# A change to a kernel

A Trainium2 kernel in Tile for eight cores. Each change is traced through the code before it is run; then its result is given, and at the end why.

## The inputs

From the reference program:

~~~python
kernel_name = 'mk_adj_preln_d1_adj_r2_febfc6'
_drawn_inputs = setup_float32
def setup_float32(seed: int=0):
    np.random.seed(seed)
    _w = jnp.asarray
    def _rec_inputs():
        import jax
        import jax.numpy as jnp
        _gk = jax.random.key(0)
        x = -0.0005207 + 1.001 * jax.random.normal(jax.random.fold_in(_gk, 1), (4096, 128), jnp.float32)
        _w = (1.0 + jnp.arange(4096, dtype=jnp.float32)) ** (-0.5)
        _w = _w / _w.mean()
        _pij = jnp.clip(0.000976562 * _w[:, None] * _w[None, :], 0.0, 1.0)
        _a = jax.random.uniform(jax.random.fold_in(_gk, 2), (4096, 4096)) < _pij
        _a = jnp.logical_or(_a, jnp.eye(4096, dtype=bool))
        _af = _a.astype(jnp.float32)
        adj = _af
        return (x, adj)
    x, adj = _rec_inputs()
    def _L0_gnn_setup():
        import jax, jax.numpy as jnp
        import numpy as np
        EPS = 1e-08
        NEG = -10000000000.0
        def _l2norm(v):
            n = jnp.sqrt(jnp.sum(v * v, axis=-1, keepdims=True))
            return v / jnp.maximum(n, EPS)
        key = jax.random.key(0)
        k1, k2, k3 = jax.random.split(key, 3)
        N, M, D = (4096, 4096, 128)
        x = jax.random.normal(k1, (N, D), dtype=jnp.float32)
        y = jax.random.normal(k2, (M, D), dtype=jnp.float32)
        adj = (jax.random.uniform(k3, (N, M)) < 0.02).astype(jnp.float32)
        adj = adj.at[jnp.arange(N), jnp.arange(N) % M].set(1.0)
        return {'x': x, 'y': y, 'adj': adj}
    _L0_gnn_all = _L0_gnn_setup()
    _L0_gnn_in = {k: v for k, v in _L0_gnn_all.items() if k in ('y',)}
    del _L0_gnn_all
    return {'x': x, 'adj': adj, 'L0_gnn_y': _L0_gnn_in['y']}
def setup_float32(seed=0):
    import zlib
    import numpy as np
    out = dict(_drawn_inputs(seed))
    spreads = {}
    factors = {}
    for name, (base, spread) in spreads.items():
        noise = np.random.default_rng([zlib.crc32(name.encode()), seed]).standard_normal(out[name].shape)
        drawn = base * np.exp(spread * noise) if base else spread * noise
        out[name] = jnp.asarray(drawn.astype(out[name].dtype))
    for name, factor in factors.items():
        out[name] = (out[name] * factor).astype(out[name].dtype)
    return out
def setup_inputs():
    return {k: jnp.asarray(v).astype(jnp.bfloat16) for k, v in setup_float32(0).items()}
~~~

## The kernel

This version passes the check below.

~~~python
import math
from concourse import mybir
from concourse.libnrt import PhysicalAddress, get_dma_mask_from_physical, logical_to_physical_core_id
from concourse.masks import make_identity
BF = mybir.dt.bfloat16
F32 = mybir.dt.float32
ALU = mybir.AluOpType
ACTF = mybir.ActivationFunctionType
N, D, R = 4096, 128, 8
Q = N // R
J = Q // 128
T = N // 128
NY = 4
TY = T // NY
NA = 8
TA = T // NA
GROUPS = (((0, 2), (2, 2), (4, 4)), ((0, 2), (2, 2), (4, 4)))
LAST = 3
TINY = 2.0 ** -60
def input_shard_spec():
    return {
        "x": (("core_a", "core_b", "hbm"), None),
        "adj": (("core_a", "core_b", "hbm"), None),
    }
def kernel(tc, ins, outs):
    nc = tc.nc
    with (
        tc.sbuf_pool(name="const", bufs=1) as cp,
        tc.sbuf_pool(name="work", bufs=10) as wp,
        tc.psum_pool(name="ps_acc", bufs=1) as pacc,
        tc.psum_pool(name="ps_s", bufs=3) as pss,
        tc.psum_pool(name="ps_m", bufs=2) as psm,
    ):
        with tc.manual_schedule():
            body(tc, nc, ins["x"], ins["adj"], ins["L0_gnn_y"], outs[0], cp, wp, pacc, pss, psm)
def body(tc, nc, x, adj, y, out, cp, wp, pacc, pss, psm):
    x_sb = cp.tile([128, J, D], BF, name="x_sb")
    kT = [cp.tile([128, 1, TY * 128], BF, name=f"kT{c}") for c in range(NY)]
    adjT = [cp.tile([128, TA, Q], BF, name=f"adjT{c}") for c in range(NA)]
    yb = [cp.tile([128, TY, D + 1], BF, name=f"yb{c}") for c in range(NY)]
    nc.sync.dma_start(out=x_sb[:].rearrange("p (h i) d -> p h i d", h=2),
                      in_=x[:, :].rearrange("(h p i) d -> p h i d", h=2, p=128))
    for c in range(NY):
        nc.sync.dma_start_transpose(out=kT[c][:], in_=y[c * TY * 128:(c + 1) * TY * 128, :])
    for a in range(NA):
        nc.sync.dma_start_transpose(out=adjT[a][:], in_=adj[:, a * TA * 128:(a + 1) * TA * 128])
    nc.scalar.preload_act_table_set("natural_log_exp_and_others")
    zeros = cp.tile([128, Q], BF, name="zeros")
    nc.vector.memset(zeros[:], 0.0)
    every = [[cp.tile([128, n, 2, D], BF, name=f"every{h}{k}") for k, (_, n) in enumerate(GROUPS[h])] for h in range(2)]
    mine = [e[0][:, 0] for e in every]
    for e in every[0]:
        nc.vector.memset(e[:], 0.0)
    ident = cp.tile([128, 128], BF, name="ident")
    make_identity(nc, ident[:])
    ones = cp.tile([128, 1], BF, name="ones")
    nc.gpsimd.memset(ones[:], 1.0)
    mean_w = cp.tile([128, 128], BF, name="mean_w")
    nc.gpsimd.memset(mean_w[:], TINY / N)
    fall = cp.tile([128, D + 1], BF, name="fall")
    nc.gpsimd.memset(fall[:, D:D + 1], 2.0 * TINY)
    ln_half = cp.tile([128, 1], F32, name="ln_half")
    nc.gpsimd.memset(ln_half[:], -math.log(2.0))
    half = cp.tile([128, TY], F32, name="half")
    nc.gpsimd.memset(half[:], -0.5)
    for c in range(NY):
        nc.gpsimd.memset(yb[c][:, :, D:D + 1], 2.0)
    for e in every[1]:
        nc.gpsimd.memset(e[:], 0.0)
    st = cp.tile([128, J, 6], F32, name="st")
    mv = cp.tile([128, J, 2], F32, name="mv")
    veps = cp.tile([128, J], F32, name="veps")
    vs = cp.tile([128, J], F32, name="vs")
    ss = cp.tile([128, J], F32, name="ss")
    lnq = cp.tile([128, J], F32, name="lnq")
    rq = cp.tile([128, J], F32, name="rq")
    rstd = cp.tile([128, J], F32, name="rstd")
    cc = cp.tile([128, J, D], BF, name="cc")
    cs = cp.tile([128, J, D], BF, name="cs")
    qn = cp.tile([128, J, D], BF, name="qn")
    qT = cp.tile([128, 2, 128, 2], BF, name="qT")
    sq = [cp.tile([128, TY * 128], BF, name=f"sq{c}") for c in range(NY)]
    misc = pacc.tile([128, 512], F32, name="misc")
    ssk, ymb = misc[:, 0:T], misc[:, 128:128 + D]
    ssm = cp.tile([128, T], F32, name="ssm")
    rk = cp.tile([128, T], F32, name="rk")
    banks = [pacc.tile([128, 512], F32, name=f"acc{h}") for h in range(2)]
    accA, accB = (b[:, 0:2 * (D + 1)].rearrange("p (i d) -> p i d", i=2) for b in banks)
    acc = [accA[:, 0], accA[:, 1], accB[:, 0], accB[:, 1]]
    base = cp.tile([128, J, D], F32, name="base")
    ysum = cp.tile([128, TA, D], F32, name="ysum")
    ysumb = cp.tile([128, TA, D], BF, name="ysumb")
    z = cp.tile([128, J], F32, name="z")
    zd = cp.tile([128, J, 128], BF, name="zd")
    r = cp.tile([128, J], F32, name="r")
    yps, ss_, es, ps_ = {}, {}, {}, {}
    def warm(n):
        w = pss.tile([128, Q], F32, name="s_ps", tag="s")
        for _ in range(n):
            nc.tensor.matmul(w[:], zeros[:, 0:128], zeros[:], start=True, stop=True)
    def square(c, eng, lo=0, hi=TY):
        s = slice(lo * 128, hi * 128)
        eng.tensor_mul(sq[c][:, s], kT[c][:, 0, s], kT[c][:, 0, s])
    def key_sums(c, lo=0, hi=TY):
        for u in range(lo, hi):
            t = c * TY + u
            nc.tensor.matmul(ssk[:, t:t + 1], sq[c][:, u * 128:(u + 1) * 128], ones[:], start=True, stop=True)
    def key_norms(c, lo=0, hi=TY):
        s = slice(c * TY + lo, c * TY + hi)
        nc.vector.tensor_scalar(ssm[:, s], ssk[:, s], 1e-16, 1.0 / 65536.0, ALU.max, ALU.mult)
        nc.gpsimd.tensor_tensor(rk[:, s], ssm[:, s], half[:, 0:hi - lo], ALU.pow)
    def y_transpose(c, lo=0, hi=TY):
        if lo == 0 and c < 2:
            yps[c] = psm.tile([128, TY, 128], BF, name="yps", tag="m")
        elif lo == 0:
            yps[c] = banks[c - 2][:].bitcast(BF).rearrange("p (u d) -> p u d", u=TY)
        for u in range(lo, hi):
            nc.tensor.transpose(yps[c][:, u, :], kT[c][:, 0, u * 128:(u + 1) * 128], ident[:])
    def y_evac(c):
        nc.vector.tensor_copy(yb[c][:, :, 0:D], yps[c][:, :, :])
    def sum_y(c, i):
        v = yb[c][:, i * TA:(i + 1) * TA, 0:D]
        if c == 0 and i == 0:
            nc.gpsimd.tensor_copy(ysum[:], v)
        else:
            nc.gpsimd.tensor_add(ysumb[:] if c == NY - 1 and i else ysum[:], ysum[:], v)
    warm(8)
    for h in range(2):
        for j in (2 * h, 2 * h + 1):
            nc.vector.bn_stats(st[:, j, :], x_sb[:, j, :])
        for j in (2 * h, 2 * h + 1):
            nc.vector.bn_aggr(mv[:, j, :], st[:, j, :])
        for j in (2 * h, 2 * h + 1):
            nc.vector.tensor_scalar(cc[:, j, :], x_sb[:, j, :], mv[:, j, 0:1], 0.0, ALU.subtract, ALU.max)
            if j < 3:
                nc.scalar.activation(cs[:, j, :], cc[:, j, :], ACTF.Square, accum_out=ss[:, j:j + 1])
    nc.vector.tensor_scalar(vs[:], mv[:, :, 1], 1e-5, 1e-16, ALU.add, ALU.mult)
    nc.vector.scalar_tensor_tensor(cs[:, 3, :], cc[:, 3, :], 1.0, cc[:, 3, :], ALU.mult, ALU.mult, accum_out=ss[:, 3:4])
    h0 = TY // 2
    square(0, nc.gpsimd, 0, h0)
    nc.vector.tensor_max(ss[:], ss[:], vs[:])
    nc.scalar.activation(lnq[:], ss[:], ACTF.Ln, scale=65536.0)
    nc.scalar.activation(rq[:], lnq[:], ACTF.Exp, scale=-0.5)
    nc.vector.tensor_scalar_add(veps[:], mv[:, :, 1], 1e-5)
    square(0, nc.vector, h0, TY)
    y_transpose(0)
    key_sums(0, 0, h0)
    key_norms(0, 0, h0)
    y_transpose(1)
    warm(2)
    qps = [pss.tile([128, 2 * J, 128], BF, name="qps", tag="s") for _ in range(2)]
    nc.scalar.activation(qn[:, 1, :], cc[:, 1, :], ACTF.Copy, scale=rq[:, 1:2])
    for j in (0, 2, 3):
        nc.vector.tensor_scalar(qn[:, j, :], cc[:, j, :], rq[:, j:j + 1], None, ALU.mult)
    square(1, nc.vector, 0, h0)
    for j in range(J):
        nc.tensor.transpose(qps[j // 2][:, j % 2, :], qn[:, j, :], ident[:])
    nc.scalar.activation(qT[:, 0].rearrange("d p i -> d i p"), qps[0][:, 0:2], ACTF.Copy)
    nc.vector.tensor_copy(qT[:, 1], qps[1][:, 0:2].rearrange("d i p -> d p i"))
    key_sums(0, h0, TY)
    key_norms(0, h0, TY)
    square(1, nc.vector, h0, TY)
    y_transpose(2, 0, h0)
    nc.scalar.activation(rstd[:], veps[:], ACTF.Ln)
    nc.scalar.activation(rstd[:], rstd[:], ACTF.Exp, scale=-0.5, bias=ln_half[:])
    qTf = qT[:].rearrange("d h p i -> d (h p i)")
    def scores(t):
        pool, tag = (psm, "m") if t >= 4 and (t - 4) % 5 in (0, 4) else (pss, "s")
        s_ps = pool.tile([128, Q], F32, name="s_ps", tag=tag)
        u = t % TY
        nc.tensor.matmul(s_ps[:], kT[t // TY][:, 0, u * 128:(u + 1) * 128], qTf, start=True, stop=True)
        ss_[t] = s_ps
        es[t] = wp.tile([128, Q], BF, name="e")
        ps_[t] = wp.tile([128, 2, 128, 2], BF, name="p")
    def exps(t, h=None):
        q = slice(0, Q) if h is None else slice(h * 256, h * 256 + 256)
        nc.scalar.activation(es[t][:, q], ss_[t][:, q], ACTF.Exp, scale=rk[:, t:t + 1])
    def mask(t, h=None):
        q = slice(0, Q) if h is None else slice(h * 256, h * 256 + 256)
        nc.vector.tensor_mul(ps_[t][:].rearrange("k h p i -> k (h p i)")[:, q], es[t][:, q], adjT[t // TA][:, t % TA, q])
    def pv(t, hs=(0, 1)):
        for h in hs:
            for i in range(2):
                nc.tensor.matmul(acc[2 * h + i], ps_[t][:, h, :, i], yb[t // TY][:, t % TY, :],
                                 start=(t == 0 and i == 0), stop=(t == T - 1), skip_group_check=True)
    def residual(j):
        nc.vector.scalar_tensor_tensor(base[:, j, :], cc[:, j, :], rstd[:, j:j + 1], x_sb[:, j, :], ALU.mult, ALU.add)
    def empty_rows():
        for h, a in enumerate((accA, accB)):
            nc.vector.tensor_scalar(z[:, 2 * h:2 * h + 2], a[:, :, D], 1e-6, None, ALU.is_lt)
    def finish(j):
        nc.vector.scalar_tensor_tensor(mine[j // 2][:, j % 2], acc[j][:, 0:D], r[:, j:j + 1], base[:, j, :], ALU.mult, ALU.add)
    def step(t):
        scores(t)
        if t < T - LAST:
            exps(t)
    es[0] = wp.tile([128, Q], BF, name="e")
    ps_[0] = wp.tile([128, 2, 128, 2], BF, name="p")
    s0 = [pss.tile([128, Q], F32, name="s_ps", tag="s") for _ in range(2)]
    for h in range(2):
        nc.tensor.matmul(s0[h][:, 0:256], kT[0][:, 0, 0:128], qTf[:, h * 256:h * 256 + 256], start=True, stop=True)
        nc.scalar.activation(es[0][:, h * 256:h * 256 + 256], s0[h][:, 0:256], ACTF.Exp, scale=rk[:, 0:1])
    step(1)
    y_transpose(2, h0, TY)
    key_sums(1)
    step(2)
    step(3)
    y_transpose(3)
    y_evac(0)
    key_norms(1)
    y_evac(2)
    y_evac(3)
    sum_y(0, 0)
    sum_y(0, 1)
    done = 0
    ahead = 3
    for t in range(T - LAST):
        while ahead < min(T - 1, t + (4 if t < 3 else 5)):
            ahead += 1
            step(ahead)
        mask(t)
        if t == 1:
            y_evac(1)
        if t == 4:
            square(2, nc.vector)
        if t == 7:
            key_sums(2)
            key_norms(2)
            sum_y(1, 0)
            sum_y(1, 1)
        if t == 8:
            square(3, nc.vector)
        if t == 11:
            key_sums(3)
            key_norms(3)
            for c in (2, 3):
                for i in range(TY // TA):
                    sum_y(c, i)
        while done < t - (3 if t < 10 else 2 if t < 20 else 1) + 1:
            pv(done)
            done += 1
            if done == 16:
                empty_rows()
        if 12 <= t < 12 + J:
            residual(t - 12)
        if 20 <= t < 20 + J:
            nc.vector.tensor_scalar_mul(zd[:, t - 20, :], ident[:], z[:, t - 20:t - 19])
        if t == 26:
            for i in range(TA):
                nc.tensor.matmul(ymb, mean_w[:], ysumb[:, i], start=(i == 0), stop=(i == TA - 1))
        if t == 28:
            nc.vector.tensor_copy(fall[:, 0:D], ymb)
    for t in range(done, T - LAST):
        pv(t)
    def fallback(j):
        nc.tensor.matmul(acc[j], zd[:, j, :], fall[:], start=False, stop=False, skip_group_check=True)
    o = out[:, :].rearrange("(r h p i) d -> h p r i d", p=128, h=2, i=2)
    with tc.collective(replica_groups=[list(range(R))], shared_outs=[e[:] for ev in every for e in ev], sems=sum(map(len, GROUPS)),
                       alternate_barrier_sems=True) as cc_:
        for h in range(2):
            for t in range(T - LAST, T):
                exps(t, h)
        fallback(0)
        fallback(1)
        for t in range(T - LAST, T):
            mask(t, 0)
            pv(t, (0,))
        mask(T - 3, 1)
        nc.vector.reciprocal(r[:, 0:2], accA[:, :, D])
        mask(T - 2, 1)
        finish(0)
        mask(T - 1, 1)
        finish(1)
        fallback(2)
        fallback(3)
        for t in range(T - LAST, T):
            pv(t, (1,))
        nc.vector.reciprocal(r[:, 2:4], accB[:, :, D])
        finish(2)
        finish(3)
        for arm in tc.SwitchCoreId([mybir.EngineType.Pool, mybir.EngineType.SP], n=256):
            rank = arm.logical % R
            chip = [logical_to_physical_core_id(arm.logical - rank + i, arm.node_id_4, trn_type="TRN2") for i in range(R)]
            masks = [get_dma_mask_from_physical(p, chip[0]) for p in chip]
            sems = iter(cc_.sems)
            pieces = [(every[h][k], *g, next(sems)) for h in range(2) for k, g in enumerate(GROUPS[h])]
            if rank:
                to = PhysicalAddress.from_phys(chip[0])
                for h in range(2):
                    for e, first, n, sem in pieces[h * len(GROUPS[0]):][:len(GROUPS[h])]:
                        if first <= rank < first + n:
                            for i in range(2):
                                cc_.remote_dma(e[:, rank - first, i], mine[h][:, i], remote_sem=sem, pid=to.pnc, routing_id=to.rid,
                                               dma_engine_mask=masks[rank])
            else:
                cc_.wait_entry_barrier(synchronizes=[e[:, int(not first):] for e, first, *_ in pieces])
                for e, first, n, sem in pieces:
                    lo = int(not first)
                    cc_.wait_inc(sem, 2 * sum(m.bit_count() for m in masks[first + lo:first + n]), acquire=[e[:, lo:]])
                for h in range(2):
                    for e, first, n, sem in pieces[h * len(GROUPS[0]):][:len(GROUPS[h])]:
                        nc.sync.dma_start(out=o[h][:, first:first + n], in_=e[:])
~~~

## The check

Each version is built for the chip and then run in the instruction-level simulator with its race detector on. The run must end, and the outputs must be finite and agree with the reference within bounds. A version can fail by a data race, a semaphore race, a deadlock, NaN or inf, wrong values, a read of memory that it has not written, or a refusal by the build. The simulator fills memory that was never written with NaN and refuses most reads of bytes that still belong to an earlier tile. Tile gives a tile its slot at its first write; tiles of one tag take their slots in the order in which the code first writes them, while other ready work may be reordered; a deadlock over slots is found when the kernel is built.

## Change 1, to the kernel above

~~~diff
--- before.py
+++ after.py
@@ -15,7 +15,7 @@
 NA = 8
 TA = T // NA
 GROUPS = (((0, 2), (2, 2), (4, 4)), ((0, 2), (2, 2), (4, 4)))
-LAST = 3
+LAST = 4
 TINY = 2.0 ** -60
 def input_shard_spec():
     return {
@@ -80,8 +80,11 @@
     qn = cp.tile([128, J, D], BF, name="qn")
     qT = cp.tile([128, 2, 128, 2], BF, name="qT")
     sq = [cp.tile([128, TY * 128], BF, name=f"sq{c}") for c in range(NY)]
+    kn = cp.tile([128, LAST, D], BF, name="kn")
+    knT = cp.tile([128, LAST * 128], BF, name="knT")
     misc = pacc.tile([128, 512], F32, name="misc")
     ssk, ymb = misc[:, 0:T], misc[:, 128:128 + D]
+    kn_ps = misc[:, 256:512].bitcast(BF)
     ssm = cp.tile([128, T], F32, name="ssm")
     rk = cp.tile([128, T], F32, name="rk")
     banks = [pacc.tile([128, 512], F32, name=f"acc{h}") for h in range(2)]
@@ -168,13 +171,14 @@
         pool, tag = (psm, "m") if t >= 4 and (t - 4) % 5 in (0, 4) else (pss, "s")
         s_ps = pool.tile([128, Q], F32, name="s_ps", tag=tag)
         u = t % TY
-        nc.tensor.matmul(s_ps[:], kT[t // TY][:, 0, u * 128:(u + 1) * 128], qTf, start=True, stop=True)
+        keys = kT[t // TY][:, 0, u * 128:(u + 1) * 128] if t < T - LAST else knT[:, (t - T + LAST) * 128:(t - T + LAST + 1) * 128]
+        nc.tensor.matmul(s_ps[:], keys, qTf, start=True, stop=True)
         ss_[t] = s_ps
         es[t] = wp.tile([128, Q], BF, name="e")
         ps_[t] = wp.tile([128, 2, 128, 2], BF, name="p")
     def exps(t, h=None):
         q = slice(0, Q) if h is None else slice(h * 256, h * 256 + 256)
-        nc.scalar.activation(es[t][:, q], ss_[t][:, q], ACTF.Exp, scale=rk[:, t:t + 1])
+        nc.scalar.activation(es[t][:, q], ss_[t][:, q], ACTF.Exp, scale=rk[:, t:t + 1] if t < T - LAST else 1.0)
     def mask(t, h=None):
         q = slice(0, Q) if h is None else slice(h * 256, h * 256 + 256)
         nc.vector.tensor_mul(ps_[t][:].rearrange("k h p i -> k (h p i)")[:, q], es[t][:, q], adjT[t // TA][:, t % TA, q])
@@ -233,6 +237,7 @@
         if t == 11:
             key_sums(3)
             key_norms(3)
+            nc.gpsimd.tensor_mul(kn[:], yb[3][:, TY - LAST:, 0:D], rk[:, T - LAST:].unsqueeze(2).broadcast_to([128, LAST, D]))
             for c in (2, 3):
                 for i in range(TY // TA):
                     sum_y(c, i)
@@ -241,6 +246,11 @@
             done += 1
             if done == 16:
                 empty_rows()
+        if t == 17:
+            for u in range(LAST):
+                nc.tensor.transpose(kn_ps[:, u * 128:(u + 1) * 128], kn[:, u, :], ident[:])
+        if t == 19:
+            nc.vector.tensor_copy(knT[:], kn_ps)
         if 12 <= t < 12 + J:
             residual(t - 12)
         if 20 <= t < 20 + J:
~~~

### Trace

1. The hunks, in order.
 - `LAST = 3` becomes 4. It sets `range(T - LAST)`, the split in `step`, the drain loop and the tail loops.
 - New SBUF tiles: `kn` [128, 4, 128] BF and `knT` [128, 512] BF. New PSUM view: `kn_ps = misc[:, 256:512].bitcast(BF)`, in the bank of `ssk` and `ymb`.
 - `scores`: for t >= 28 the stationary operand comes from `knT`.
 - `exps`: for t >= 28 the scale is 1.0 in place of `rk[:, t:t + 1]`.
 - t == 11: a GpSimd multiply writes `kn` from `yb[3]` and `rk`.
 - t == 17: four transposes into `kn_ps`. t == 19: a VectorE copy into `knT`.

2. Shapes of the new view. `misc` is 512 fp32, which is one 2 KiB bank. Columns 256:512 are 256 fp32, or 512 bf16 after the bitcast, and four transposes of 128 columns fill exactly that. `ssk` uses fp32 columns 0:32 and `ymb` uses 128:256, so no bytes are shared. The SBUF growth is 1 KiB + 1 KiB per partition, which is small.

3. Do the new transposes damage an open accumulation in that bank? The Trainium skill's PSUM page says that a transpose of 2-byte elements clears the bank's written bits and overwrites. Each `key_sums` matmul carries start and stop together, so nothing there remains open; the last of them, for c = 3, is written at t == 11. The `ymb` group is issued at t == 26, after the transposes at t == 17, and its i = 0 matmul has `start`. TensorE matmuls start and complete in program order, so no group is cut. Each run of the transposes is 128 elements with an even start, so pairs fall on aligned words.

4. Is `kn` fed by written data, and is the arithmetic right? `yb[3][:, TY - LAST:, 0:D]` with TY = 8 is tiles 4..7 of block 3, t = 28..31. `y_evac(3)` wrote them before the loop. `rk[:, 28:32]` is written by `key_norms(3)` one line earlier, on the same GpSimd engine, over lo = 0, hi = 8, columns 24:32. The consumer uses the same partitions, and Tile orders the tile dependence. The operands are SBUF, so GpSimd is allowed. Shape [128, 4, 1] broadcast to [128, 4, 128] matches.
 The values agree as well: `rk` is 256 over the key norm, formerly applied per partition in the exponential and now folded into each key row before the transpose. The query side carries 1/256 of the norm. The scale 1.0 is therefore consistent up to bf16 rounding.

5. Is `knT` written before `scores(28)`? `ahead` reaches t + 5 from t = 3 on, so at t = 23 the while loop issues `step(28)`. `knT` is written at t == 19, the transposes at t == 17. Index for t = 28: (28 - 32 + 4) * 128 = 0; for t = 31: 384:512. In range, and written first.

6. Can PSUM slots deadlock with four held score tiles? Tags: (28 - 4) % 5 = 4, tag m; (29 - 4) % 5 = 0, tag m; 30 gives 1 and 31 gives 2, tag s. Two tiles sit in two m slots and two in three s slots. At t = 27 `ahead` stops at min(31, 32) = 31. Tile 27 gives 3, tag s, and its exponential is in `step(27)`, issued at t = 22, so that slot is freed. Earlier m tiles such as 24 are read by their own exponential as well. The four held tiles are read in the tail by `exps(t, h)`. The work tags have 10 slots each, and at most about six tiles are live. No cycle.

7. The drain. At t = 27 the last trip pushes `done` to 27, since `done < t - 1 + 1`. `for t in range(done, T - LAST)` then does `pv(27)`. The tail does 28..31 under `range(T - LAST, T)`. Every key tile is accumulated once, and `stop` falls at t == 31.

8. Which events are keyed to a fixed t, and do all still fall inside the shorter loop? `range(T - LAST)` was range(29), t = 0..28; it is now range(28), t = 0..27. The events: t == 1, 4, 7, 8, 11, 17, 19, all inside. `residual` covers 12..15. `zd` covers 20..23. The `ymb` matmuls sit at t == 26, inside. The remaining one is
 `if t == 28: nc.vector.tensor_copy(fall[:, 0:D], ymb)`.
 Under the old bound the final trip was exactly t = 28. Under the new bound t ends at 27, so this line never emits an instruction.

9. Does any other line write `fall[:, 0:D]`? The only other writer is `nc.gpsimd.memset(fall[:, D:D + 1], 2.0 * TINY)`, which fills column 128 alone. That write gives the tile its slot, so the tile is live, but columns 0..127 are never written. It is a `const` tile and no line copies into it later.

10. Is the unwritten part read? `fallback(j)` issues `nc.tensor.matmul(acc[j], zd[:, j, :], fall[:], ...)`, with all 129 columns as the moving operand, for j = 0..3 on every core. No condition guards it. `zd` being mostly zero does not help: the simulator holds NaN in unwritten bytes, and zero times NaN is NaN. Columns 0..127 of every `acc[j]` would then be NaN, and `finish(j)` would carry them into `mine` and out through the remote writes.

11. Weighing. The key folding, the shared bank, the slots and the drain all close. One fault stands and is certain on every schedule: the shorter loop drops the copy of the mean of y into `fall`, and `fallback(0)` reads 128 columns that nothing wrote. The read of unwritten memory is met first; the NaN that it would spread follows from it. The forecast is a failure on that read.

Verdict before the run: it reads memory that it has not written, or goes out of bounds (chance of passing: 2 in 100).

### Result

The version read memory that it had not written, or went out of bounds.

~~~text
concourse.bass_interp.WorkerFailure: Worker process crashed during simulation: 1 (exit code 1), 2 (exit code 1), 3 (exit code 1), 4 (exit code 1), 5 (exit code 1), 6 (exit code 1), 7 (exit code 1), 8 (exit code 1)
Worker 1 raised RuntimeError: Attempt to read data for sbuf tensor fall_162 (id: 33) accessed memory that's partially uninitialized
(The other workers' errors are in this exception's `raised`, and on stderr.)
~~~

## Trying a fix

Steps 8 to 10 found this fault: `LAST = 4` ends `range(T - LAST)` at t = 27, so `if t == 28:` never emits the copy, and `fallback(0)` reads `fall` with columns 0 to 127 unwritten. The message names that tile, `fall_162`, as partially uninitialized, on workers 1 to 8.

~~~diff
--- before.py
+++ after.py
@@ -259,5 +259,5 @@
             for i in range(TA):
                 nc.tensor.matmul(ymb, mean_w[:], ysumb[:, i], start=(i == 0), stop=(i == TA - 1))
-        if t == 28:
+        if t == T - LAST - 1:
             nc.vector.tensor_copy(fall[:, 0:D], ymb)
     for t in range(done, T - LAST):
~~~

The copy now falls in the last trip, t = 27, after the `ymb` matmuls of t = 26 and before `fallback(0)`. All 129 columns of `fall` are then written. No tile, slot or count is added. The remaining risk is a second fault hidden so far: the bf16 rounding of `kn`, the shared bank of `kn_ps`, or the order around the four held score tiles. Steps 3, 4 and 6 speak against these. Chance of passing: 85 in 100.

The patched version read memory that it had not written, or went out of bounds.

~~~text
concourse.bass_interp.WorkerFailure: Worker process crashed during simulation: 1 (exit code 1), 2 (exit code 1), 3 (exit code 1), 4 (exit code 1), 5 (exit code 1), 6 (exit code 1), 7 (exit code 1), 8 (exit code 1)
Worker 1 raised RuntimeError: Attempt to read data for sbuf tensor p_617 (id: 119) accessed memory that's potentially conflicting with
- p_500 (line 178, id: 99)
(The other workers' errors are in this exception's `raised`, and on stderr.)
~~~

### A second try, on top of the first

The run shows the first fault gone and another one it hid: the message no longer names `fall`. Worker 1 reads `p_617`, whose bytes still belong to `p_500`, created at line 178. The tail fills second halves by literals: `mask(T - 3, 1)`, `mask(T - 2, 1)`, `mask(T - 1, 1)`, which are tiles 29, 30 and 31. With `LAST = 4` the tail starts at 28. The loop of `mask(t, 0)` fills only columns 0:256 of `ps_[28]`, yet `pv(t, (1,))` over `range(T - LAST, T)` reads columns 256:512 as well. With `bufs=10`, tile 28 takes the slot of tile 18, so likely these are `p_617` and `p_500`. Step 7 counted accumulations, not the masks feeding them. The repair must mask half 1 of every tail tile before that `pv`; the first literal becomes a loop from `T - LAST`.

~~~diff
--- before.py
+++ after.py
@@ -276,5 +276,6 @@
             mask(t, 0)
             pv(t, (0,))
-        mask(T - 3, 1)
+        for t in range(T - LAST, T - 2):
+            mask(t, 1)
         nc.vector.reciprocal(r[:, 0:2], accA[:, :, D])
         mask(T - 2, 1)
~~~

The loop masks half 1 of tiles 28 and 29, and the two lines kept mask 30 and 31, so every half that `pv` reads is written. `exps(t, 1)` already covers 28 to 31. One VectorE multiply is added before `finish(0)`, with no new tile or semaphore. No further literal tied to a tail of three remains in the printed code. Left over is a value or race fault not reached so far, such as the rounding of `kn`, which looks small. Chance of passing: 91 in 100.

The patched version passed the check.

The last run confirms both repairs together: the check passes with the copy at t = 27 and half 1 of all four tail tiles masked. The patch cures both faults and keeps the folded keys; it was not run on a chip. The matmuls under `if t == 26:` are still tied to a literal, and a `LAST` of 6 or more would leave them outside the loop. The first try's "on workers 1 to 8" says more than its message: `fall_162` is named for worker 1 alone, and for workers 2 to 8 only a crash is printed.

## Why change 1 failed

The rule for `fall` is the check's refusal of reads of unwritten memory. The old kernel was protected because its last trip was exactly t = 28.

The second fault falls under the check's other refusal: a read of bytes that still belong to an earlier tile. A tile's slot holds the earlier tile's bytes until its own writes cover them, and a write of one half does not cover the other. The old kernel was protected because its tail began at tile 29, which is `T - 3`, so the three masks written out by hand matched `LAST = 3`.

A chip would likely be harmed too (not run). The fallback matmul takes whatever SBUF holds in `fall`, and where `z` is 1 those bytes enter `acc[j]` in place of the mean scaled by `TINY`. For tile 28, `pv(28, (1,))` would likely add the products left from an earlier tile, in place of its own, to the sums of `accB`.

The trace in hindsight. The forecast was right, by the right cause, and the first message settles it by naming `fall`.

Step 11 is false in "One fault stands": there were two. Step 7 opened the way with "The tail does 28..31 under `range(T - LAST, T)`". That holds for `pv` and for `mask(t, 0)`, but not for the half-1 masks. The run after the first try showed this fault.

Step 4's "1/256 of the norm" is misstated: `rq` is 1 over 256 times the query norm, and the step's conclusion stands. The patched version keeps the folded keys, the shared bank and the four held score tiles, and passes, which bears out the conclusions of steps 3 to 6.

To carry over. When a change alters a constant that bounds a loop, check every literal trip number compared inside the loop and every hand-unrolled list in the tail that assumed the old count, and ask which buffer, or which part of one, loses its only writer or never gets one.
